# A change to a kernel

A Trainium2 kernel in raw Bass. Each change is traced through the code before it is run; then its result is given, and at the end why.

## The inputs

From the reference program:

~~~python
kernel_name = 'mk_adaln_d1_jaxref_r8_0cb672'
_drawn_inputs = setup_inputs
def setup_inputs(seed: int=0):
    np.random.seed(seed)
    _w = jnp.asarray
    def _L0_attn_setup():
        import jax, jax.numpy as jnp
        import numpy as np
        HEADS = 8
        BLOCK = 32
        key = jax.random.key(seed)
        ks = jax.random.split(key, 4)
        b, n, d, f = (4, 512, 128, 128)
        x = jax.random.normal(ks[0], (b, n, d), dtype=jnp.float32)
        w_qkv = jax.random.normal(ks[1], (3 * d, d), dtype=jnp.float32) * d ** (-0.5)
        w_out = jax.random.normal(ks[2], (d, d), dtype=jnp.float32) * d ** (-0.5)
        b_out = jnp.zeros((d,), dtype=jnp.float32)
        proj = jax.random.normal(ks[3], (HEADS, d // HEADS, f), dtype=jnp.float32) * (d // HEADS) ** (-0.5)
        return {'x': x, 'w_qkv': w_qkv, 'w_out': w_out, 'b_out': b_out, 'proj': proj}
    _L0_attn_in = _L0_attn_setup()
    def _L0_ffn_setup():
        import jax, jax.numpy as jnp
        import numpy as np
        E, D, F, GATE_DIM = (8, 128, 512, 16)
        B, T = (2, 256)
        key = jax.random.key(seed)
        ks = jax.random.split(key, 7)
        s = 0.02
        return {'hidden_states': jax.random.normal(ks[0], (B, T, D), dtype=jnp.float32), 'w_red': jax.random.normal(ks[1], (D, GATE_DIM), dtype=jnp.float32) * s, 'wg': jax.random.normal(ks[2], (E, GATE_DIM), dtype=jnp.float32), 'w1': jax.random.normal(ks[3], (E, D, F), dtype=jnp.float32) * s, 'b1': jax.random.normal(ks[4], (E, F), dtype=jnp.float32) * s, 'w2': jax.random.normal(ks[5], (E, F, D), dtype=jnp.float32) * s, 'b2': jax.random.normal(ks[6], (E, D), dtype=jnp.float32) * s}
    _L0_ffn_in = _L0_ffn_setup()
    _L0_c = _w((lambda *s: np.random.randn(*s).astype(np.float32) * 0.05)(4, 128))
    _L0_wmod = _w((lambda *s: np.random.randn(*s).astype(np.float32) * 0.05)(128, 6 * 128) * 128 ** (-0.5))
    _d = {'L0_attn_x': _L0_attn_in['x'], 'L0_attn_w_qkv': _L0_attn_in['w_qkv'], 'L0_attn_w_out': _L0_attn_in['w_out'], 'L0_attn_b_out': _L0_attn_in['b_out'], 'L0_attn_proj': _L0_attn_in['proj'], 'L0_ffn_w_red': _L0_ffn_in['w_red'], 'L0_ffn_wg': _L0_ffn_in['wg'], 'L0_ffn_w1': _L0_ffn_in['w1'], 'L0_ffn_b1': _L0_ffn_in['b1'], 'L0_ffn_w2': _L0_ffn_in['w2'], 'L0_ffn_b2': _L0_ffn_in['b2'], 'L0_c': _L0_c, 'L0_wmod': _L0_wmod}
    _x0 = _d['L0_attn_x']
    _d['L0_attn_x'] = jax.random.normal(jax.random.fold_in(jax.random.key(seed), 1), (4, 1024, 128), dtype=_x0.dtype)
    del _x0
    return _d
def setup_inputs(seed=0):
    import zlib
    import numpy as np
    out = dict(_drawn_inputs(seed))
    spreads = {'L0_attn_b_out': (0.0, 0.341)}
    factors = {'L0_attn_proj': 8.0,
     'L0_ffn_w_red': 8.0,
     'L0_ffn_wg': 8.0,
     'L0_ffn_w1': 8.0,
     'L0_ffn_b1': 8.0,
     'L0_ffn_w2': 8.0,
     'L0_ffn_b2': 23.641}
    for name, (base, spread) in spreads.items():
        noise = np.random.default_rng([zlib.crc32(name.encode()), seed]).standard_normal(out[name].shape)
        drawn = base * np.exp(spread * noise) if base else spread * noise
        out[name] = jnp.asarray(drawn.astype(out[name].dtype))
    for name, factor in factors.items():
        out[name] = (out[name] * factor).astype(out[name].dtype)
    return out
~~~

## The kernel

This version passes the check below. Parts that the changes do not touch are left out, as marked.

~~~python
from contextlib import ExitStack
import concourse.bass as bass
from concourse import mybir
P = 128
ALU = mybir.AluOpType
ACT = mybir.ActivationFunctionType
AX = mybir.AxisListType
F32 = mybir.dt.float32
F32R = mybir.dt.float32r
# ... lines 10 to 20 stand in the diff
    GT = TG * P
    NG = T // GT
    GB_ = N // GT
    BLK = 32
    NC = P // BLK
    VW = HD + 1
    HH = H // 2
# ... lines 28 to 31 left out
    RING = 6
    WHOLE = SLOTS // RING * RING
# ... lines 34 to 39 stand in the diff
    sorted_rows = nc.dram_tensor("sorted_rows", [DUMMY + P, R], F32, kind="Internal").ap()
    ctx = ExitStack()
    with ctx:
        def sb(name, shape, dt=F32):
            return ctx.enter_context(nc.sbuf_tensor(name, shape, dt))
# ... lines 45 to 57 stand in the diff
        wmod_sb = sb("wmod_sb", [P, 6 * D])
        cT = sb("cT", [P, B])
        ecT = sb("ecT", [P, B])
        siluT = sb("siluT", [P, B])
        silu_bc = sb("silu_bc", [P, B, P])
        modT = sb("modT", [P, 2, NG])
# ... lines 64 to 70 stand in the diff
        wg_n = sb("wg_n", [E, 4])
        wg_u = sb("wg_u", [E, GD])
# ... lines 73 to 77 left out
        ident = sb("ident", [P, P])
        before = sb("before", [P, P], BF16)
# ... lines 80 to 88 left out
        neg_half = sb("neg_half", [P, TG])
        ln1_rs = sb("ln1_rs", [P, TG])
# ... lines 91 to 98 stand in the diff
        a_sb = sb("a_sb", [P, 2, HH, TG, BLK])
        vbd = sb("vbd", [P, TG, H, NC, VW])
# ... lines 101 to 156 left out
        y2 = sb("y2", [P, 2, D])
        yo = sb("yo", [P, RING, D])
# ... lines 159 to 176 stand in the diff
        s_neg = sem("s_neg"); s_xb = sem("s_xb"); s_rec = sem("s_rec"); s_gbs = sem("s_gbs"); s_scat = sem("s_scat")
# ... lines 178 to 184 stand in the diff
        f_out = [sem(f"f_out{b}") for b in range(RING)]
        block = ctx.enter_context(nc.Block())
        def pad_region(eng, e):
            row = eng.value_load(carry_i[0:1, e:e + 1], min_val=e * REGION, max_val=e * REGION + T)
# ... lines 189 to 203 stand in the diff
            sp.dma_start(by_expert[:, :, 0:F], w1.rearrange("e d f -> d e f")).then_inc(l_exp, 16)
            sp.dma_start(w2_sb[:, :].rearrange("p (e c d) -> p e c d", e=E, c=FC),
                         w2.rearrange("e (c p) d -> p e c d", p=P)).then_inc(l_exp, 16)
            sp.dma_start(b1_cols[:, :], b1_t).then_inc(l_exp, 16)
            sp.dma_start(by_expert[:, :, F:F + D], b2.rearrange("(a e) f -> a e f", a=1).partition_broadcast(P)).then_inc(l_exp, 16)
            sp.wait_ge(c_dve, 1)
            sp.dma_start(sorted_rows[DUMMY:DUMMY + P, :], pad_rec[:, :]).then_inc(s_tail, 16)
            def copy_record(g, first):
                sp.wait_ge(s_h2, g + 1)
                sp.sem_inc(seq_sp, 1)
                if not first:
                    sp.wait_ge(s_scat, 16 * TG * g)
                sp.dma_start(rec[:, :, 0:D], h2m[:, :, :]).then_inc(s_rec, 16)
                sp.dma_start(rec[:, :, D:2 * D], x2[:, :, :]).then_inc(s_rec, 16)
# ... lines 218 to 227 left out
            def load_slot(s, b):
                row = sp.value_load(row_i[0:1, bass.ds(s, 1)], min_val=0, max_val=DUMMY)
                sp.dma_start(rin[:, b, :], sorted_rows[bass.ds(row, P), :]).then_inc(f_in[b], 16)
            def reload_slot(s, b):
                sp.wait_ge(f_yd, s - RING + 1)
                load_slot(s, b)
            for s, row in enumerate(first_rows):
                sp.dma_start(rin[:, s, :], sorted_rows[bass.ds(row, P), :]).then_inc(f_in[s], 16)
# ... lines 236 to 241 left out
        def _(pool):
            g_ = nc.gpsimd
# ... lines 244 to 249 stand in the diff
            g_.iota(slot_no[:, :], [[1, SLOTS]], base=0, channel_multiplier=0, allow_small_or_imprecise_dtypes=True)
            g_.iota(rev[:, :], [[-1, E]], base=E, channel_multiplier=0, allow_small_or_imprecise_dtypes=True)
            g_.iota(ids[:, :], [[P, NT]], base=0, channel_multiplier=1,
                    allow_small_or_imprecise_dtypes=True).then_inc(c_pool, 1)
            pool.wait_ge(c_pool, 4)
            g_.affine_select(out=ident[:, :], in_=ident[:, :], compare_op=ALU.not_equal, fill=1.0,
                             base=0, pattern=[[-1, P]], channel_multiplier=1).then_inc(c_pool, 1)
            g_.affine_select(out=before[:, :], in_=ones_b[:, :], compare_op=ALU.is_gt, fill=0.0,
                             base=0, pattern=[[1, P]], channel_multiplier=-1).then_inc(c_pool, 1)
            g_.affine_select(out=blk_mask[:, :, :], in_=blk_mask[:, :, :], compare_op=ALU.is_ge, fill=0.0,
                             base=0, pattern=[[-BLK, NC], [0, VW]], channel_multiplier=1).then_inc(c_pool, 1)
# ... lines 261 to 273 stand in the diff
            def norm1_apply(g):
                pool.wait_ge(l_x, 16)
                pool.wait_ge(s_ln1, 3 * g + 3)
                rsqrt(ln1_rs[:, :], ln1_ve[:, :], s_rs1)
                g_.tensor_tensor(xc[:, :, :], x_all[:, bass.ds(g * TG, TG), :], ln1_mv[:, :, 0:1].broadcast_to([P, TG, D]),
                                 ALU.subtract).then_inc(s_xc, 1)
                pool.wait_ge(s_rs1, g + 1)
                pool.wait_ge(s_xc, g)
                pool.wait_ge(s_xt, g)
                g_.tensor_tensor(xn[:, :, :], xc[:, :, :], ln1_rs[:, :].unsqueeze(2).broadcast_to([P, TG, D]),
                                 ALU.mult).then_inc(s_xn, 1)
            pool.wait_ge(s_ln1, 3)
# ... lines 286 to 296 stand in the diff
                pool.wait_ge(s, value)
                pool.sem_inc(seq_pool, 1)
            def residual_base(g, first):
                pool.wait_ge(l_x, 16)
                pool.wait_ge(l_x0, 16)
                pool.wait_ge(set_bout, 1)
                if not first:
# ... lines 304 to 313 stand in the diff
                g_.tensor_tensor(h2[:, :, :], h2[:, :, :], ln2_rs[:, :].unsqueeze(2).broadcast_to([P, TG, D]), ALU.mult).then_inc(s_nm, 1)
                pool.wait_ge(s_nm, g + 1)
# ... lines 316 to 318 left out
                g_.tensor_tensor(h2m[:, :, :], h2[:, :, :], mod_bc[:, bass.ds(g // GB_, 1), 1, :].broadcast_to([P, TG, D]),
                                 ALU.add).then_inc(s_h2, 1)
            def build_scale(g, first):
# ... lines 322 to 327 left out
                g_.tensor_copy(to[:, :, 3 * D:3 * D + 1], ids[:, bass.ds(g * TG, TG)].unsqueeze(2)).then_inc(s_ids, 1)
# ... lines 329 to 343 left out
            def step(g, nxt=False, prev=False, prev2=False, prev3=False, firstp=False, firstp2=False):
                if prev2:
                    norm2_scale(g - 2, firstp2)
                if prev3:
                    scatter(g - 3)
                if prev:
                    residual_base(g - 1, firstp)
                if nxt:
                    norm1_apply(g + 1)
# ... lines 353 to 360 stand in the diff
                    build_scale(g - 2, firstp2)
# ... lines 362 to 368 stand in the diff
            step(3, nxt=True, prev=True, prev2=True, prev3=True)
            with pool.Fori(4, NG - 1) as g:
# ... lines 371 to 392 left out
                pool.wait_ge(f_out[b], 16 * ((SLOTS - b + RING - 1) // RING))
        @block.scalar
# ... lines 395 to 405 stand in the diff
                between()
# ... lines 407 to 424 stand in the diff
                act.wait_ge(s_v, g + 1)
                if not first:
                    act.wait_ge(s_vbd, g)
                nc.scalar.copy(vals[:, :, :, :].rearrange("p t h d -> p (t h d)"), t_ps).then_inc(s_vs, 1)
            def keep_h2T(g):
                act.wait_ge(s_h2t, g + 1)
                nc.scalar.copy(h2T[:, :, :].rearrange("p t d -> p (t d)"), t_ps if is_last(g) else m_ps).then_inc(s_h2ts, 1)
            def keep_logits(g):
# ... lines 433 to 435 left out
                nc.scalar.copy(lg_sb[:, :, :].rearrange("p t e -> p (t e)"), (ps[:, 6, :] if is_last(g) else m_ps)[:, 0:TG * E]).then_inc(s_lgs, 1)
            def gate_exp(g):
                act.wait_ge(s_lgd, g + 1)
                nc.scalar.activation(lge[:, :, :], lgd[:, :, :], ACT.Exp).then_inc(s_ex, 1)
# ... lines 440 to 473 stand in the diff
                gate_exp(g)
            act.wait_ge(s_table, 1)
# ... lines 476 to 478 left out
            def keep_in(s, b):
                act.wait_ge(f_t, s + 1)
                nc.scalar.copy(sT[:, b, :], ps[:, 2 + b, 0:P]).then_inc(f_ts, 1)
            def gelu(s, b):
                e = act.value_load(exp_i[0:1, bass.ds(s, 1)], min_val=0, max_val=E - 1)
                for j in range(FC // 2):
                    act.wait_ge(f_h, 2 * s + j + 1)
                    for i in range(2):
                        c_ = 2 * j + i
# ... lines 488 to 502 left out
        def _(pe):
            mm = nc.tensor.matmul
            def keep_busy(n, bank):
                for _ in range(n):
# ... lines 507 to 517 stand in the diff
                    pe.wait_ge(s_vs, g)
# ... lines 519 to 535 stand in the diff
                else:
# ... lines 537 to 575 stand in the diff
                for t in range(TG):
                    for q in range(HH):
                        last = mm(o_ps[q * BLK:(q + 1) * BLK, t * NC * VW:(t + 1) * NC * VW], a_sb[:, half, q, t, :],
                                  vbd[:, t, half * HH + q, :, :].rearrange("p c d -> p (c d)"), start=True, stop=True)
                last.then_inc(s_av, 1)
            def project_out(g, bank=m_ps):
                pe.wait_ge(s_ot, g + 1)
                pe.wait_ge(set_wog, 1)
                for t in range(TG):
                    last = mm(bank[:, t * P:(t + 1) * P], oT[:, t, :], wo_g[:, bass.ds(g // GB_, 1), :].rearrange("p a d -> p (a d)"),
# ... lines 586 to 596 stand in the diff
                for t in range(TG):
                    last = nc.tensor.transpose(bank[:, t * P:(t + 1) * P], h2m_of(g)[:, t, :], ident[:, :])
# ... lines 599 to 604 left out
            def rank(g):
                pe.wait_ge(s_pick, g + 1)
                for t in range(TG):
                    for u in range(t + 1):
                        mm(m_ps[:, t * E:(t + 1) * E], before[:, :] if u == t else ones_b[:, :], pick[:, u, :],
                           start=(u == 0), stop=(u == t))
# ... lines 611 to 619 stand in the diff
                        gate(g - 2)
                    if h == 5 and prev:
                        if prev2:
                            pe.wait_ge(s_lgs, g - 1)
                        project_out(g - 1)
# ... lines 625 to 634 stand in the diff
                        if h == 5:
                            setup_turns()
                        if h == 7:
                            setup_gate()
                    if h == 0 and prev:
                        if isinstance(g, int) and g == 1:
                            pe.wait_ge(set_gate, 1)
                        apply_values(g - 1, 0, isinstance(g, int) and g == 1)
                    if h == 2 and prev2:
                        if not (isinstance(g, int) and g == 2):
                            pe.wait_ge(s_pos, g - 2)
                        pe.wait_ge(s_x2, g - 1)
# ... lines 647 to 663 stand in the diff
            project_out(NG - 1, t_ps)
            gate(NG - 2)
            pe.wait_ge(s_lgs, NG - 1)
# ... lines 667 to 673 left out
            def turn_in(s, b, k):
                pe.wait_ge(f_in[b], 16 * (k + 1))
                nc.tensor.transpose(ps[:, 2 + b % 2, 0:P], rin[:, b, 0:D], ident[:, :]).then_inc(f_t, 1)
            def hidden(s, b):
                pe.wait_ge(f_w, s + 1)
                pe.wait_ge(f_ts, s + 1)
                for j in range(FC // 2):
                    for i in range(2):
                        c_ = 2 * j + i
# ... lines 683 to 719 left out
        def _(dve):
# ... lines 721 to 732 left out
            def norm1_moments(g):
                dve.wait_ge(s_ln1, 3 * g + 1)
                dve.sem_inc(seq_dve, 1)
                for t in range(TG):
                    last = v.bn_aggr(ln1_mv[:, t, :], ln1_st[:, t, :])
                last.then_inc(s_ln1, 1)
# ... lines 739 to 749 stand in the diff
            dve.wait_ge(c_exp, 1)
            v.tensor_scalar(ecT[:, :], ecT[:, :], 1.0, None, ALU.add).then_inc(c_dve, 1)
            dve.wait_ge(c_dve, 2)
            v.reciprocal(ecT[:, :], ecT[:, :]).then_inc(c_dve, 1)
            dve.wait_ge(c_dve, 3)
            v.tensor_tensor(siluT[:, :], cT[:, :], ecT[:, :], ALU.mult).then_inc(set_silu, 1)
            dve.wait_ge(s_rs1, 1)
# ... lines 757 to 784 stand in the diff
            v.tensor_copy(vbd[:, :, :, :, HD:VW].rearrange("p t h c o -> p (t h) (c o)"),
                          blk_mask[:, :, 0].unsqueeze(1).broadcast_to([P, TG * H, NC])).then_inc(c_dve, 1)
            def setup_rows(b):
                dve.wait_ge(p_rows, b + 1)
# ... lines 789 to 796 stand in the diff
                dve.wait_ge(c_wg, 2)
                v.tensor_scalar(wg_n[:, 1:2], wg_n[:, 0:1], 1e-8, None, ALU.max).then_inc(c_wg, 1)
            def setup_wg():
                dve.wait_ge(c_wgr, 1)
                v.tensor_scalar(wg_u[:, :], wg_sb[:, :], wg_n[:, 2:3], None, ALU.mult).then_inc(set_wg, 1)
            rows = mod_bc[:, :, 0:4:3, :]
            def setup_mod_a():
                dve.wait_ge(set_rows, B)
# ... lines 805 to 809 left out
            def setup_mod_b():
# ... lines 811 to 814 left out
                for j in range(2):
                    last = v.scalar_tensor_tensor(out=rows[:, :, j, :], in0=signs[:, :, j, :], scalar=-1.0, in1=mags[:, :, j, :],
                                                  op0=ALU.add, op1=ALU.mult)
# ... lines 818 to 836 stand in the diff
                    dve.wait_ge(s_av, 2 * g)
                last = v.tensor_scalar(vbd[:, :, :, c, 0:HD].rearrange("p t h d -> p (t h) d"),
# ... lines 839 to 843 left out
            def normalise_sum(g, half):
                dve.wait_ge(s_av, 2 * g + half + 1)
                v.tensor_scalar(den[:, :], o3[:, :, HD], 1e-8, None, ALU.add).then_inc(s_nrm, 1)
            def normalise_inverse(g, half):
                dve.wait_ge(s_nrm, 2 * (2 * g + half) + 1)
                v.reciprocal(rden[:, :], den[:, :]).then_inc(s_nrm, 1)
            def normalise_out(g, half):
                dve.wait_ge(s_nrm, 2 * (2 * g + half) + 2)
# ... lines 852 to 933 left out
            def step(g, prev, prev2, nxt, first=False, firstp=False, firstp2=False):
                for h in range(H):
# ... lines 936 to 976 left out
                    if h == 4:
# ... lines 978 to 983 left out
                        if prev2:
                            route_first(g - 2)
# ... lines 986 to 992 stand in the diff
                        if prev:
                            norm2_stats(g - 1)
                        if prev2:
# ... lines 996 to 1001 stand in the diff
                        if prev:
# ... lines 1003 to 1112 left out
def kernel(**inputs):
# ... lines 1114 to 1116 left out
    nc = bacc.Bacc("TRN2", target_bir_lowering=False, num_devices=1)
# ... lines 1118 to 1125 stand in the diff
        args.append(nc.dram_tensor(f"in_{name}", a.shape, mybir.dt.from_np(a.dtype), kind="ExternalInput").ap())
    shape = inputs["L0_attn_x"].shape
# ... lines 1128 to 1131 left out
~~~

## The check

Each version is built for the chip and then run in the instruction-level simulator with its race detector on. The run must end, and the outputs must be finite and agree with the reference within bounds. A version can fail by a data race, a semaphore race, a deadlock, NaN or inf, wrong values, a read of memory that it has not written, or a refusal by the build. The simulator fills memory that was never written with NaN and refuses most reads of bytes that still belong to an earlier tile.

## Change 1, to the kernel above

~~~diff
--- before.py
+++ after.py
@@ -10,11 +10,11 @@
 BF16 = mybir.dt.bfloat16
 I32 = mybir.dt.int32
 EPS = 1e-5
-def adaln_kernel(nc, x, w_qkv, w_out, b_out, proj, w_red, wg, w1, b1_t, w2, b2, c_cols, wmod, out):
+def adaln_kernel(nc, x, w_qkvT, w_outT, b_out, proj, w_redT, wg, w1, b1_t, w2, b2, c_cols, wmod, out):
     B, N, D = x.shape
     H, HD, FEAT = proj.shape
     E, _, F = w1.shape
-    GD = w_red.shape[1]
+    GD = w_redT.shape[0]
     T = B * N
     NT = T // P
     TG = 4
@@ -34,6 +34,8 @@
     HEAD = RING - 1
     BODY = HEAD + (SLOTS - 1 - HEAD) // RING * RING
     R = 3 * D + 1
+    PAIRS = ((0, 2), (1, 3), (4, 6), (5, 7))
+    NP_ = len(PAIRS)
     assert D == P and FEAT == P and H * HD == P and HH == NC and 2 * HD == BLK
     xf = x.rearrange("b n d -> (b n) d")
     of = out.rearrange("b n d -> (b n) d")
@@ -45,13 +47,13 @@
         def sem(name):
             return ctx.enter_context(nc.semaphore(name))
         x_all = sb("x_all", [P, NT, D])
-        wqkv_sb = sb("wqkv_sb", [P, 3, D])
-        proj_bd = sb("proj_bd", [P, H, FEAT])
-        mix_hi = sb("mix_hi", [P, 2, H, FEAT], F32R)
-        mix_lo = sb("mix_lo", [P, 2, H, FEAT], F32R)
-        wvT = sb("wvT", [P, P])
-        wo_sb = sb("wo_sb", [P, P])
-        wo_perm = sb("wo_perm", [P, P])
+        wqkvT = sb("wqkvT", [P, 3, D])
+        proj_sb = sb("proj_sb", [P, FEAT])
+        own = sb("own", [P, H])
+        parity = sb("parity", [P, 2])
+        proj_m = sb("proj_m", [P, 2, FEAT])
+        proj_hi = sb("proj_hi", [P, 2, FEAT], F32R)
+        proj_lo = sb("proj_lo", [P, 2, FEAT], F32R)
         woT = sb("woT", [P, P])
         wo_g = sb("wo_g", [P, B, P])
         bout_bc = sb("bout_bc", [P, D])
@@ -64,7 +66,6 @@
         mod_bc = sb("mod_bc", [P, B, 4, D])
         signs = sb("signs", [P, B, 2, D])
         mags = sb("mags", [P, B, 2, D])
-        wred_sb = sb("wred_sb", [P, GD])
         wredT = sb("wredT", [GD, P])
         wg_sb = sb("wg_sb", [E, GD])
         wg_sq = sb("wg_sq", [E, GD])
@@ -91,8 +92,8 @@
         xc = sb("xc", [P, TG, D])
         xn = sb("xn", [P, TG, D])
         hT = sb("hT", [P, GT])
-        hT_hi = sb("hT_hi", [P, 2, GT], F32R)
-        hT_lo = sb("hT_lo", [P, 2, GT], F32R)
+        qk_hi = sb("qk_hi", [P, 2, 2, GT], F32R)
+        qk_lo = sb("qk_lo", [P, 2, 2, GT], F32R)
         vals = sb("vals", [P, TG, H, HD])
         ebuf = sb("ebuf", [P, 2, 2, GT])
         phi = sb("phi", [P, 4, 2, GT])
@@ -159,18 +160,18 @@
         tok = sb("tok", [P, RING], I32)
         ps = ctx.enter_context(nc.psum_tensor("ps", [P, 8, 512], F32))
         x_ps = [ps[:, 2 * i:2 * i + 2, :] for i in range(2)]
-        a_ps = ps[:, 4, 0:GT // NC]
+        a_ps = ps[:, 4, 0:2 * (GT // NC)]
         t_ps = ps[:, 5, :]
         o_ps = ps[:, 6, 0:TG * NC * VW]
         h_ps = [ps[:, 4 * i:4 * i + 2, :] for i in range(2)]
         m_ps = ps[:, 7, :]
         l_attn = sem("l_attn"); l_mod = sem("l_mod"); l_c = sem("l_c"); l_gate = sem("l_gate"); l_x0 = sem("l_x0"); l_x = sem("l_x")
         l_exp = sem("l_exp")
-        c_pool = sem("c_pool"); c_dve = sem("c_dve"); c_mix = sem("c_mix"); c_exp = sem("c_exp"); set_silu = sem("set_silu")
-        p_mix = sem("p_mix"); p_cols = sem("p_cols"); p_wv = sem("p_wv"); p_rows = sem("p_rows"); p_turn = sem("p_turn"); p_gate = sem("p_gate")
-        set_khi = sem("set_khi"); set_mix = sem("set_mix"); set_cols = sem("set_cols"); set_wv = sem("set_wv"); set_rows = sem("set_rows")
+        c_pool = sem("c_pool"); c_dve = sem("c_dve"); c_own = sem("c_own"); c_proj = sem("c_proj"); c_exp = sem("c_exp"); set_silu = sem("set_silu")
+        p_cols = sem("p_cols"); p_rows = sem("p_rows"); p_turn = sem("p_turn"); p_gate = sem("p_gate")
+        set_proj = sem("set_proj"); set_cols = sem("set_cols"); set_rows = sem("set_rows")
         set_mod = sem("set_mod"); c_mod = sem("c_mod"); set_turn = sem("set_turn"); set_gate = sem("set_gate"); set_wg = sem("set_wg")
-        set_perm = sem("set_perm"); c_wg = sem("c_wg"); c_wgr = sem("c_wgr"); set_wog = sem("set_wog"); set_bout = sem("set_bout")
+        c_wg = sem("c_wg"); c_wgr = sem("c_wgr"); set_wog = sem("set_wog"); set_bout = sem("set_bout")
         s_x = sem("s_x"); s_a = sem("s_a"); s_av = sem("s_av"); s_y = sem("s_y"); s_xt = sem("s_xt")
         s_v = sem("s_v"); s_h2t = sem("s_h2t"); s_lg = sem("s_lg"); s_rk = sem("s_rk")
         s_exp = sem("s_exp"); s_asb = sem("s_asb"); s_ht = sem("s_ht"); s_h2ts = sem("s_h2ts"); s_ex = sem("s_ex")
@@ -178,7 +179,7 @@
         s_phi = sem("s_phi"); s_ln1 = sem("s_ln1"); s_xn = sem("s_xn"); s_vbd = sem("s_vbd"); s_nrm = sem("s_nrm")
         s_on = sem("s_on"); s_ot = sem("s_ot"); s_x2 = sem("s_x2"); s_ln2 = sem("s_ln2"); s_h2 = sem("s_h2")
         s_rt = sem("s_rt"); s_pick = sem("s_pick"); s_sc = sem("s_sc"); s_lgd = sem("s_lgd"); s_ps = sem("s_ps"); s_pos = sem("s_pos")
-        s_hi = sem("s_hi"); s_lo = sem("s_lo"); s_vs = sem("s_vs"); s_nh = sem("s_nh"); s_lgs = sem("s_lgs"); s_ids = sem("s_ids"); s_xc = sem("s_xc"); s_nm = sem("s_nm"); s_gs = sem("s_gs"); s_pr = sem("s_pr"); f_s = sem("f_s"); seq_pool = sem("seq_pool"); seq_dve = sem("seq_dve"); seq_sp = sem("seq_sp"); s_rs1 = sem("s_rs1"); s_rs2 = sem("s_rs2"); s_tab = sem("s_tab"); s_cr = sem("s_cr"); s_table = sem("s_table"); s_tail = sem("s_tail")
+        s_qk = sem("s_qk"); s_hi = sem("s_hi"); s_lo = sem("s_lo"); s_vs = sem("s_vs"); s_nh = sem("s_nh"); s_lgs = sem("s_lgs"); s_ids = sem("s_ids"); s_xc = sem("s_xc"); s_nm = sem("s_nm"); s_gs = sem("s_gs"); s_pr = sem("s_pr"); f_s = sem("f_s"); seq_pool = sem("seq_pool"); seq_dve = sem("seq_dve"); seq_sp = sem("seq_sp"); s_rs1 = sem("s_rs1"); s_rs2 = sem("s_rs2"); s_tab = sem("s_tab"); s_cr = sem("s_cr"); s_table = sem("s_table"); s_tail = sem("s_tail")
         f_in = [sem(f"f_in{b}") for b in range(RING)]
         f_t = sem("f_t"); f_table = sem("f_table"); f_ts = sem("f_ts"); f_w = sem("f_w"); f_h = sem("f_h"); f_g = sem("f_g")
         f_y = sem("f_y"); f_yd = sem("f_yd");
@@ -189,15 +190,15 @@
             eng.dma_start(sorted_rows[bass.ds(row, P), :], pad_rec[:, :]).then_inc(s_tail, 16)
         @block.sync
         def _(sp):
-            sp.dma_start(wqkv_sb[:, :, :], w_qkv.rearrange("(j r) d -> r j d", j=3)).then_inc(l_attn, 16)
-            sp.dma_start(proj_bd[:, 0, :], proj.rearrange("h k f -> (h k) f")).then_inc(l_attn, 16)
             xt = xf.rearrange("(t p) d -> p t d", p=P)
             sp.dma_start(x_all[:, 0:TG, :], xt[:, 0:TG, :]).then_inc(l_x0, 16)
             sp.dma_start(cT[:, :], c_cols).then_inc(l_c, 16)
             sp.dma_start(wmod_sb[:, :], wmod).then_inc(l_mod, 16)
-            sp.dma_start(wo_sb[:, :], w_out).then_inc(l_gate, 16)
+            sp.dma_start(proj_sb[:, :], proj.rearrange("h k f -> (h k) f")).then_inc(l_attn, 16)
+            sp.dma_start(wqkvT[:, :, :], w_qkvT.rearrange("d (j r) -> d j r", j=3)).then_inc(l_attn, 16)
+            sp.dma_start(woT[:, :], w_outT).then_inc(l_gate, 16)
             sp.dma_start(bout_bc[:, :], b_out.rearrange("(a d) -> a d", a=1).partition_broadcast(P)).then_inc(l_gate, 16)
-            sp.dma_start(wred_sb[:, :], w_red).then_inc(l_gate, 16)
+            sp.dma_start(wredT[:, :], w_redT).then_inc(l_gate, 16)
             sp.dma_start(wg_sb[:, :], wg).then_inc(l_gate, 16)
             sp.dma_start(x_all[:, TG:NT, :], xt[:, TG:NT, :]).then_inc(l_x, 16)
             by_expert = w1b2[:, :].rearrange("p (e f) -> p e f", e=E)
@@ -244,6 +245,7 @@
             g_.memset(ident[:, :], 0.0).then_inc(c_pool, 1)
             g_.memset(ones_b[:, :], 1.0).then_inc(c_pool, 1)
             g_.memset(blk_mask[:, :, :], 1.0).then_inc(c_pool, 1)
+            g_.memset(own[:, :], 1.0).then_inc(c_own, 1)
             g_.memset(neg_half[:, :], -0.5)
             g_.iota(tiles128[:, :], [[P, NT]], base=0, channel_multiplier=0, allow_small_or_imprecise_dtypes=True)
             g_.iota(region0[:, :], [[REGION, E]], base=0, channel_multiplier=0, allow_small_or_imprecise_dtypes=True)
@@ -261,13 +263,12 @@
             pool.wait_ge(c_pool, 7)
             g_.affine_select(out=blk_mask[:, :, :], in_=blk_mask[:, :, :], compare_op=ALU.is_ge, fill=0.0,
                              base=BLK - 1, pattern=[[BLK, NC], [0, VW]], channel_multiplier=-1).then_inc(c_pool, 1)
-            pool.wait_ge(l_attn, 32)
-            g_.affine_select(out=proj_bd[:, 1:H, :], in_=proj_bd[:, 0:1, :].broadcast_to([P, H - 1, FEAT]),
-                             compare_op=ALU.is_ge, fill=0.0, base=-HD,
-                             pattern=[[-HD, H - 1], [0, FEAT]], channel_multiplier=1).then_inc(c_pool, 1)
-            pool.wait_ge(c_pool, 9)
-            g_.affine_select(out=proj_bd[:, :, :], in_=proj_bd[:, :, :], compare_op=ALU.is_ge, fill=0.0,
-                             base=HD - 1, pattern=[[HD, H], [0, FEAT]], channel_multiplier=-1).then_inc(c_pool, 1)
+            pool.wait_ge(c_own, 1)
+            g_.affine_select(out=own[:, :], in_=own[:, :], compare_op=ALU.is_ge, fill=0.0,
+                             base=0, pattern=[[-HD, H]], channel_multiplier=1).then_inc(c_own, 1)
+            pool.wait_ge(c_own, 2)
+            g_.affine_select(out=own[:, :], in_=own[:, :], compare_op=ALU.is_ge, fill=0.0,
+                             base=HD - 1, pattern=[[HD, H]], channel_multiplier=-1).then_inc(c_own, 1)
             def rsqrt(out, in_, done):
                 n = in_.shape[0]
                 g_.tensor_tensor(out, in_, neg_half[0:n, 0:in_.shape[1]], ALU.pow).then_inc(done, 1)
@@ -286,11 +287,10 @@
             rsqrt(ln1_rs[:, :], ln1_ve[:, :], s_rs1)
             def setup_rows():
                 pool.wait_ge(set_mod, 1)
-                pool.wait_ge(set_turn, 1)
+                pool.wait_ge(l_gate, 64)
                 g_.tensor_tensor(wo_g[:, :, :], woT[:, :].unsqueeze(1).broadcast_to([P, B, P]), mod_bc[:, :, 0, :],
                                  ALU.mult).then_inc(set_wog, 1)
                 pool.wait_ge(set_wog, 1)
-                pool.wait_ge(l_gate, 64)
                 g_.tensor_tensor(mod_bc[:, :, 0, :], mod_bc[:, :, 0, :],
                                  bout_bc[:, :].unsqueeze(1).broadcast_to([P, B, D]), ALU.mult).then_inc(set_bout, 1)
             def wait_then(s, value):
@@ -304,10 +304,6 @@
                     pool.wait_ge(s_x2, g)
                 g_.tensor_tensor(xb[:, :, :], x_all[:, bass.ds(g * TG, TG), :],
                                  mod_bc[:, bass.ds(g // GB_, 1), 0, :].broadcast_to([P, TG, D]), ALU.add).then_inc(s_xb, 1)
-            def split_lo(g):
-                pool.wait_ge(s_hi, g + 1)
-                g_.tensor_tensor(hT_lo[:, bass.ds(g % 2, 1), :].rearrange("p a n -> p (a n)"), hT[:, :],
-                                 hT_hi[:, bass.ds(g % 2, 1), :].rearrange("p a n -> p (a n)").bitcast(F32), ALU.subtract).then_inc(s_lo, 1)
             def norm2_scale(g, first):
                 pool.wait_ge(s_rs2, g + 1)
                 pool.wait_ge(s_nh, g + 1)
@@ -353,8 +349,6 @@
                 if isinstance(g, int) and g == 0:
                     pool.wait_ge(c_wg, 3)
                     rsqrt(wg_n[:, 2:3], wg_n[:, 1:2], c_wgr)
-                if nxt:
-                    split_lo(g + 1)
                 if isinstance(g, int) and g == 0:
                     setup_rows()
                 if prev2:
@@ -362,7 +356,6 @@
                 if prev:
                     pool.wait_ge(s_ln2, 3 * g)
                     rsqrt(ln2_rs[:, :], ln2_ve[:, :], s_rs2)
-            split_lo(0)
             step(0, nxt=True)
             step(1, nxt=True, prev=True, firstp=True)
             step(2, nxt=True, prev=True, prev2=True, firstp2=True)
@@ -395,11 +388,8 @@
         def _(act):
             act.wait_ge(l_c, 16)
             nc.scalar.activation(ecT[:, :], cT[:, :], ACT.Exp, scale=-1.0).then_inc(c_exp, 1)
-            def keep_mix_k(i):
-                act.wait_ge(p_mix, 2 * i + 2)
-                nc.scalar.copy(mix_hi[:, 1, 4 * i:4 * i + 4, :].rearrange("p h f -> p (h f)"), ps[:, 2 * i + 1, :]).then_inc(set_khi, 1)
-            def exp_head(g, h, between):
-                act.wait_ge(s_x, 2 * (H * g + h + 1))
+            def exp_unit(g, h, between):
+                act.wait_ge(s_x, H * g + h + 1)
                 if not (isinstance(g, int) and g == 0 and h < 2):
                     act.wait_ge(s_phi, 2 * (H * g + h - 1))
                 nc.scalar.activation(ebuf[:, h % 2, :, :], x_ps[h % 2], ACT.Relu, scale=-1.0).then_inc(s_neg, 1)
@@ -407,18 +397,23 @@
                 act.wait_ge(s_neg, H * g + h + 1)
                 for j in range(2):
                     nc.scalar.activation(ebuf[:, h % 2, j, :], ebuf[:, h % 2, j, :], ACT.Exp, scale=-1.0).then_inc(s_exp, 1)
-            def keep_a(g, h, first):
-                act.wait_ge(s_a, H * g + h + 1)
-                if h % HH == 0 and not first:
-                    act.wait_ge(s_av, 2 * g + h // HH - 1)
-                nc.scalar.copy(a_sb[:, h // HH, h % HH, :, :], a_ps.rearrange("p (t s) -> p t s", t=TG)).then_inc(s_asb, 1)
+            def keep_a(g, k, first):
+                act.wait_ge(s_a, NP_ * g + k + 1)
+                if k % 2 == 0 and not first:
+                    act.wait_ge(s_av, 2 * g + k // 2 - 1)
+                nc.scalar.copy(a_sb[:, k // 2, k % 2:HH:2, :, :],
+                               a_ps.rearrange("p (i t s) -> p i t s", i=2, t=TG)).then_inc(s_asb, 1)
+            def keep_qk_hi(g, j, first):
+                act.wait_ge(s_qk, 2 * g + j + 1)
+                if not first:
+                    act.wait_ge(s_x, H * (g - 1) - 1 + j)
+                nc.scalar.copy(qk_hi[:, bass.ds(g % 2, 1), j, :].rearrange("p a n -> p (a n)"), t_ps).then_inc(s_hi, 1)
             def keep_hT(g, first):
                 act.wait_ge(s_xt, g + 1)
                 if first:
                     act.wait_ge(set_cols, 1)
                 else:
                     act.wait_ge(s_v, g)
-                    act.wait_ge(s_lo, g)
                 nc.scalar.activation(hT[:, :], t_ps, ACT.Identity, bias=modT[:, 0, bass.ds(g, 1)],
                                      scale=modT[:, 1, bass.ds(g, 1)]).then_inc(s_ht, 1)
             def keep_v(g, first):
@@ -440,34 +435,35 @@
             def step(g, now, prev, prev2, nxt, first=False, first2=False):
                 for h in range(H):
                     def older():
-                        if h < 2 and prev:
-                            keep_a(g - 1, h + 6, first2)
-                        if h >= 2 and now:
-                            keep_a(g, h - 2, first)
+                        if h == 1 and prev:
+                            keep_a(g - 1, 3, first2)
+                        if h >= 3 and h % 2 == 1 and now:
+                            keep_a(g, (h - 3) // 2, first)
                     if h == 3 and prev2:
                         keep_h2T(g - 2)
                     if h == 4 and prev2:
                         keep_logits(g - 2)
                     if now:
-                        exp_head(g, h, older)
+                        exp_unit(g, h, older)
                     else:
                         older()
                     if h == 0 and now:
                         keep_v(g, first)
                     if h == 5 and prev2:
                         gate_exp(g - 2)
-                    if h == 5 and nxt:
+                    if h == 4 and nxt:
                         keep_hT(g + 1, False)
-            keep_mix_k(0)
+                    if h >= 5 and h < 7 and nxt:
+                        keep_qk_hi(g + 1, h - 5, first)
             keep_hT(0, True)
-            keep_mix_k(1)
+            keep_qk_hi(0, 0, True)
+            keep_qk_hi(0, 1, True)
             step(0, True, False, False, True, first=True)
             step(1, True, True, False, True, first2=True)
             with act.Fori(2, NG - 1) as g:
                 step(g, True, True, True, True)
             step(NG - 1, True, True, True, False)
-            keep_a(NG - 1, H - 2, False)
-            keep_a(NG - 1, H - 1, False)
+            keep_a(NG - 1, NP_ - 1, False)
             for g in (NG - 2, NG - 1):
                 keep_h2T(g)
                 keep_logits(g)
@@ -507,11 +503,7 @@
                     mm(bank, ones_b[:, :], ones_b[:, :].unsqueeze(1).broadcast_to([P, 4, P]), start=True, stop=True)
             pe.wait_ge(c_pool, 2)
             keep_busy(11, m_ps)
-            pe.wait_ge(c_pool, 10)
-            pe.wait_ge(l_attn, 32)
-            def fold(j, i):
-                mm(ps[:, 2 * i + j, :], wqkv_sb[:, j, :], proj_bd[:, 4 * i:4 * i + 4, :].rearrange("p h f -> p (h f)"),
-                   start=True, stop=True).then_inc(p_mix, 1)
+            pe.wait_ge(c_pool, 8)
             def turn_xn(g, first):
                 pe.wait_ge(s_xn, g + 1)
                 if not first:
@@ -519,17 +511,21 @@
                 for t in range(TG):
                     last = nc.tensor.transpose(t_ps[:, t * P:(t + 1) * P], xn[:, t, :], ident[:, :])
                 last.then_inc(s_xt, 1)
-            fold(0, 0)
-            fold(1, 0)
             pe.wait_ge(set_silu, 1)
             pe.wait_ge(l_mod, 16)
             for j in range(2):
                 last = mm(ps[:, 6, 8 * j:8 * j + B], wmod_sb[:, j * D:(j + 1) * D], siluT[:, :], start=True, stop=True)
             last.then_inc(p_cols, 1)
             turn_xn(0, True)
-            fold(0, 1)
-            fold(1, 1)
-            nc.tensor.transpose(ps[:, 4, 0:P], wqkv_sb[:, 2, :], ident[:, :]).then_inc(p_wv, 1)
+            def project_in(g, j):
+                if j == 0:
+                    pe.wait_ge(s_ht, g + 1)
+                else:
+                    pe.wait_ge(s_lo, 2 * g + 1)
+                mm(t_ps, wqkvT[:, j, :], hT[:, :], start=True, stop=True).then_inc(s_qk, 1)
+            pe.wait_ge(l_attn, 32)
+            project_in(0, 0)
+            project_in(0, 1)
             def setup_rows(b):
                 if b == 0:
                     pe.wait_ge(set_silu, 2)
@@ -537,39 +533,38 @@
                     pe.wait_ge(set_rows, b)
                 mm(m_ps, silu_bc[:, b, :], wmod_sb[:, 2 * D:6 * D], start=True, stop=True).then_inc(p_rows, 1)
             def setup_turns():
-                pe.wait_ge(set_perm, 1)
-                pe.wait_ge(l_gate, 64)
-                nc.tensor.transpose(ps[:, 6, 0:P], wo_perm[:, :], ident[:, :])
-                nc.tensor.transpose(ps[0:GD, 6, P:2 * P], wred_sb[:, :], ident[:, :])
                 pe.wait_ge(set_wg, 1)
                 nc.tensor.transpose(ps[0:GD, 6, 2 * P:2 * P + E], wg_u[:, :], ident[0:E, 0:E]).then_inc(p_turn, 1)
             def setup_gate():
                 pe.wait_ge(set_turn, 1)
+                pe.wait_ge(l_gate, 64)
                 mm(ps[:, 6, 0:E], wredT[:, :], wgT[:, :], start=True, stop=True).then_inc(p_gate, 1)
-            def feats(g, h):
-                if h == 0:
-                    pe.wait_ge(s_lo, g + 1)
+            def feats(g, h, par):
+                j, heads = h % 2, PAIRS[h // 2]
+                if h < 2:
+                    pe.wait_ge(s_lo, 2 * g + j + 1)
                 if isinstance(g, int) and g == 0 and h < 2:
-                    pe.wait_ge(set_mix, h + 1)
-                hi, lo = (part[:, bass.ds(g % 2, 1), :].rearrange("p a n -> p (a n)") for part in (hT_hi, hT_lo))
-                for j in range(2):
-                    if not (isinstance(g, int) and g == 0 and h < 2):
-                        pe.wait_ge(s_phi, 2 * (H * g + h) - 3 + j)
-                    mm(x_ps[h % 2][:, j, :], mix_lo[:, j, h, :], hi, start=True, stop=False)
-                    mm(x_ps[h % 2][:, j, :], mix_hi[:, j, h, :], lo, start=False, stop=False)
-                    mm(x_ps[h % 2][:, j, :], mix_hi[:, j, h, :], hi, start=False, stop=True).then_inc(s_x, 1)
-            def scores(g, h):
-                pe.wait_ge(s_phi, 2 * (H * g + h + 1))
-                if not (isinstance(g, int) and g == 0 and h == 0):
-                    pe.wait_ge(s_asb, H * g + h)
-                for t in range(TG):
-                    for c_ in range(NC):
-                        at = t * P + c_ * BLK
-                        last = mm(a_ps[c_ * BLK:(c_ + 1) * BLK, t * BLK:(t + 1) * BLK],
-                                  phi[:, h % 4, 1, at:at + BLK], phi[:, h % 4, 0, at:at + BLK], start=True, stop=True)
+                    pe.wait_ge(set_proj, 1)
+                else:
+                    pe.wait_ge(s_phi, 2 * (H * g + h) - 2)
+                for wt, mv, first, last in ((proj_lo, qk_hi, True, False), (proj_hi, qk_lo, False, False), (proj_hi, qk_hi, False, True)):
+                    for i, head in enumerate(heads):
+                        at = slice((head // 2) * BLK, (head // 2 + 1) * BLK)
+                        done = mm(x_ps[h % 2][:, i, :], wt[at, head % 2, :], mv[at, par, j, :], start=first, stop=last)
+                done.then_inc(s_x, 1)
+            def scores(g, k):
+                pe.wait_ge(s_phi, 2 * (H * g + 2 * k + 2))
+                if not (isinstance(g, int) and g == 0 and k == 0):
+                    pe.wait_ge(s_asb, NP_ * g + k)
+                for i in range(2):
+                    for t in range(TG):
+                        for c_ in range(NC):
+                            at = t * P + c_ * BLK
+                            last = mm(a_ps[c_ * BLK:(c_ + 1) * BLK, i * P + t * BLK:i * P + (t + 1) * BLK],
+                                      phi[:, k % 2 * 2 + i, 1, at:at + BLK], phi[:, k % 2 * 2 + i, 0, at:at + BLK], start=True, stop=True)
                 last.then_inc(s_a, 1)
             def apply_values(g, half, first):
-                pe.wait_ge(s_asb, H * g + HH * (half + 1))
+                pe.wait_ge(s_asb, NP_ * g + 2 * (half + 1))
                 pe.wait_ge(s_vbd, g + 1)
                 if not first:
                     pe.wait_ge(s_on, 2 * g + half)
@@ -586,11 +581,9 @@
                               start=True, stop=True)
                 last.then_inc(s_y, 1)
             def values(g):
-                if isinstance(g, int) and g == 0:
-                    pe.wait_ge(set_wv, 1)
-                pe.wait_ge(s_ht, g + 1)
+                pe.wait_ge(s_lo, 2 * g + 2)
                 for t in range(TG):
-                    last = mm(t_ps[:, t * P:(t + 1) * P], hT[:, t * P:(t + 1) * P], wvT[:, :], start=True, stop=True)
+                    last = mm(t_ps[:, t * P:(t + 1) * P], hT[:, t * P:(t + 1) * P], wqkvT[:, 2, :], start=True, stop=True)
                 last.then_inc(s_v, 1)
             def turn_h2(g, bank=m_ps):
                 pe.wait_ge(s_h2, g + 1)
@@ -611,9 +604,9 @@
                 for t in range(TG):
                     last = mm(m_ps[:, TG * E:(TG + 1) * E], ones_b[:, :], pick[:, t, :], start=(t == 0), stop=(t == TG - 1))
                 last.then_inc(s_rk, 1)
-            def step(g, prev, prev2, nxt):
+            def step(g, par, prev, prev2, nxt):
                 for h in range(H):
-                    feats(g, h)
+                    feats(g, h, par)
                     if h == 0:
                         values(g)
                     if h == 3 and prev2:
@@ -625,10 +618,10 @@
                     if h == 7 and prev2:
                         pe.wait_ge(s_x2, g)
                         rank(g - 2)
-                    if h < 2 and prev:
-                        scores(g - 1, h + 6)
-                    if h >= 2:
-                        scores(g, h - 2)
+                    if h == 1 and prev:
+                        scores(g - 1, 3)
+                    if h >= 3 and h % 2 == 1:
+                        scores(g, (h - 3) // 2)
                     if isinstance(g, int) and g == 0:
                         if h < B:
                             setup_rows(h)
@@ -647,17 +640,24 @@
                         turn_h2(g - 2)
                     if h == 2 and prev:
                         apply_values(g - 1, 1, False)
+                    if h == 4 and nxt:
+                        turn_xn(g + 1, False)
                     if h == 5 and nxt:
-                        turn_xn(g + 1, False)
-            step(0, False, False, True)
-            step(1, True, False, True)
-            with pe.Fori(2, NG - 1) as g:
-                step(g, True, True, True)
-            step(NG - 1, True, True, False)
-            for half in range(2):
-                scores(NG - 1, H - 2 + half)
-                keep_busy(5, x_ps[0][:, 0, :])
-                apply_values(NG - 1, half, False)
+                        project_in(g + 1, 0)
+                    if h == 6 and nxt:
+                        project_in(g + 1, 1)
+            step(0, 0, False, False, True)
+            step(1, 1, True, False, True)
+            step(2, 0, True, True, True)
+            with pe.Fori(3, NG - 2, 2) as g:
+                step(g, 1, True, True, True)
+                step(g + 1, 0, True, True, True)
+            step(NG - 1, 1, True, True, False)
+            apply_values(NG - 1, 0, False)
+            keep_busy(5, x_ps[0][:, 0, :])
+            scores(NG - 1, NP_ - 1)
+            keep_busy(5, x_ps[0][:, 0, :])
+            apply_values(NG - 1, 1, False)
             pe.wait_ge(s_pos, NG - 2)
             turn_h2(NG - 2)
             keep_busy(4, x_ps[0][:, 0, :])
@@ -739,11 +739,10 @@
             def norm1_variance(g):
                 dve.wait_ge(s_ln1, 3 * g + 2)
                 v.tensor_scalar(ln1_ve[:, :], ln1_mv[:, :, 1], EPS, None, ALU.add).then_inc(s_ln1, 1)
-            def split_hi(g, first):
-                dve.wait_ge(s_ht, g + 1)
-                if not first:
-                    dve.wait_ge(s_x, 2 * H * (g - 1))
-                v.tensor_copy(hT_hi[:, bass.ds(g % 2, 1), :].rearrange("p a n -> p (a n)"), hT[:, :]).then_inc(s_hi, 1)
+            def split_lo(g, j):
+                dve.wait_ge(s_hi, 2 * g + j + 1)
+                v.tensor_tensor(qk_lo[:, bass.ds(g % 2, 1), j, :].rearrange("p a n -> p (a n)"), t_ps,
+                                qk_hi[:, bass.ds(g % 2, 1), j, :].rearrange("p a n -> p (a n)").bitcast(F32), ALU.subtract).then_inc(s_lo, 1)
             norm1_stats(0, range(TG), True)
             norm1_moments(0)
             norm1_variance(0)
@@ -757,28 +756,22 @@
             for t in range(TG):
                 last = v.tensor_scalar(xn[:, t, :], x_all[:, t, :], ln1_mv[:, t, 0:1], ln1_rs[:, t:t + 1], ALU.subtract, ALU.mult)
             last.then_inc(s_xn, 1)
-            def split_mix(j, i, part):
-                at = slice(4 * i, 4 * i + 4)
-                hi, lo = (m[:, j, at, :].rearrange("p h f -> p (h f)") for m in (mix_hi, mix_lo))
-                if part == "hi":
-                    return v.tensor_copy(hi, ps[:, 2 * i + j, :])
-                return v.tensor_tensor(lo, ps[:, 2 * i + j, :], hi.bitcast(F32), ALU.subtract)
-            for i in range(2):
-                dve.wait_ge(p_mix, 2 * i + 1)
-                split_mix(0, i, "hi").then_inc(c_mix, 1)
-                dve.wait_ge(c_mix, i + 1)
-                split_mix(0, i, "lo")
-                if i == 0:
-                    dve.wait_ge(p_cols, 1)
-                    v.tensor_copy(modT[:, 0, :].rearrange("p (b r) -> p b r", b=B), ps[:, 6, 0:B].unsqueeze(2).broadcast_to([P, B, GB_]))
-                    v.tensor_scalar(modT[:, 1, :].rearrange("p (b r) -> p b r", b=B), ps[:, 6, 8:8 + B].unsqueeze(2).broadcast_to([P, B, GB_]),
-                                    1.0, None, ALU.add).then_inc(set_cols, 1)
-                dve.wait_ge(set_khi, i + 1)
-                split_mix(1, i, "lo").then_inc(set_mix, 1)
-                if i == 0:
-                    split_hi(0, True)
-            dve.wait_ge(p_wv, 1)
-            v.tensor_copy(wvT[:, :], ps[:, 4, 0:P]).then_inc(set_wv, 1)
+            dve.wait_ge(p_cols, 1)
+            v.tensor_copy(modT[:, 0, :].rearrange("p (b r) -> p b r", b=B), ps[:, 6, 0:B].unsqueeze(2).broadcast_to([P, B, GB_]))
+            v.tensor_scalar(modT[:, 1, :].rearrange("p (b r) -> p b r", b=B), ps[:, 6, 8:8 + B].unsqueeze(2).broadcast_to([P, B, GB_]),
+                            1.0, None, ALU.add).then_inc(set_cols, 1)
+            dve.wait_ge(c_own, 3)
+            v.tensor_reduce(parity[:, :], own[:, :].rearrange("p (q r) -> p r q", r=2), AX.X, ALU.add).then_inc(c_proj, 1)
+            dve.wait_ge(c_proj, 1)
+            dve.wait_ge(l_attn, 32)
+            v.tensor_tensor(proj_m[:, :, :], proj_sb[:, :].unsqueeze(1).broadcast_to([P, 2, FEAT]),
+                            parity[:, :].unsqueeze(2).broadcast_to([P, 2, FEAT]), ALU.mult).then_inc(c_proj, 1)
+            dve.wait_ge(c_proj, 2)
+            v.tensor_copy(proj_hi[:, :, :], proj_m[:, :, :]).then_inc(c_proj, 1)
+            dve.wait_ge(c_proj, 3)
+            v.tensor_tensor(proj_lo[:, :, :], proj_m[:, :, :], proj_hi[:, :, :].bitcast(F32), ALU.subtract).then_inc(set_proj, 1)
+            split_lo(0, 0)
+            split_lo(0, 1)
             dve.wait_ge(set_silu, 1)
             v.tensor_copy(silu_bc[:, :, :], siluT[:, :].unsqueeze(2).broadcast_to([P, B, P])).then_inc(set_silu, 1)
             v.tensor_copy(carry[:, :], region0[:, :]).then_inc(s_cr, 1)
@@ -789,8 +782,6 @@
                 v.tensor_copy(mod_bc[:, b, :, :].rearrange("p j d -> p (j d)"), m_ps).then_inc(set_rows, 1)
             def setup_norms():
                 dve.wait_ge(l_gate, 64)
-                v.tensor_copy(wo_perm[:, :].rearrange("p (q s d) -> p s q d", q=HH, s=2),
-                              wo_sb[:, :].rearrange("p (s q d) -> p s q d", q=HH, s=2)).then_inc(set_perm, 1)
                 v.tensor_tensor(wg_sq[:, :], wg_sb[:, :], wg_sb[:, :], ALU.mult).then_inc(c_wg, 1)
                 dve.wait_ge(c_wg, 1)
                 v.tensor_reduce(wg_n[:, 0:1], wg_sq[:, :], AX.X, ALU.add).then_inc(c_wg, 1)
@@ -818,19 +809,18 @@
                 last.then_inc(set_mod, 1)
             def setup_turns():
                 dve.wait_ge(p_turn, 1)
-                v.tensor_copy(woT[:, :], ps[:, 6, 0:P])
-                v.tensor_copy(wredT[:, :], ps[0:GD, 6, P:2 * P])
                 v.tensor_copy(wgT[:, :], ps[0:GD, 6, 2 * P:2 * P + E]).then_inc(set_turn, 1)
             def setup_gate():
                 dve.wait_ge(p_gate, 1)
                 v.tensor_copy(w_gate[:, :], ps[:, 6, 0:E]).then_inc(set_gate, 1)
             def features(g, h):
-                if not (isinstance(g, int) and g == 0 and h < 4):
-                    dve.wait_ge(s_a, H * g + h - 3)
-                for j in range(2):
-                    dve.wait_ge(s_exp, 2 * (H * g + h) + j + 1)
-                    v.scalar_tensor_tensor(out=phi[:, h % 4, j, :], in0=x_ps[h % 2][:, j, :], scalar=0.0,
-                                           in1=ebuf[:, h % 2, j, :], op0=ALU.max, op1=ALU.add).then_inc(s_phi, 1)
+                k = h // 2
+                if not (isinstance(g, int) and g == 0 and k < 2):
+                    dve.wait_ge(s_a, NP_ * g + k - 1)
+                for i in range(2):
+                    dve.wait_ge(s_exp, 2 * (H * g + h) + i + 1)
+                    v.scalar_tensor_tensor(out=phi[:, k % 2 * 2 + i, h % 2, :], in0=x_ps[h % 2][:, i, :], scalar=0.0,
+                                           in1=ebuf[:, h % 2, i, :], op0=ALU.max, op1=ALU.add).then_inc(s_phi, 1)
             def keep_values(g, c, first):
                 dve.wait_ge(s_vs, g + 1)
                 if not first:
@@ -986,7 +976,7 @@
                     if h == 5 and prev:
                         residual(g - 1)
                     if h == 5 and nxt:
-                        split_hi(g + 1, False)
+                        split_lo(g + 1, 0)
                     if h == 6:
                         if prev2:
                             score_sum(g - 2)
@@ -996,6 +986,8 @@
                             score_inverse(g - 2, firstp2)
                         if prev:
                             norm2_moments(g - 1)
+                    if h == 6 and nxt:
+                        split_lo(g + 1, 1)
                     if h == 7:
                         if prev2:
                             position_rows(g - 2)
@@ -1118,8 +1110,10 @@
     arrays, args = {}, []
     for name in _INS:
         a = np.ascontiguousarray(inputs[name])
-        if name == "L0_c":
+        if name in ("L0_c", "L0_attn_w_qkv", "L0_ffn_w_red"):
             a = np.ascontiguousarray(a.T)
+        if name == "L0_attn_w_out":
+            a = np.ascontiguousarray(a.T.reshape(2, 4, 16, P).transpose(1, 0, 2, 3).reshape(P, P))
         if name == "L0_ffn_b1":
             a = np.ascontiguousarray(a.reshape(a.shape[0], -1, P).transpose(2, 0, 1).reshape(P, -1))
         arrays[f"in_{name}"] = a
~~~

### Trace

1. The hunks in order.
 - Signature: weights arrive transposed and `GD = w_redT.shape[0]`. `PAIRS` and `NP_` (4) are new.
 - Buffers: `proj_bd`, the mix buffers, `wvT`, `wo_sb`, `wo_perm`, `wred_sb` and the hT splits go. `wqkvT`, `proj_sb`, `own`, `parity`, `proj_m`, `proj_hi/lo` and `qk_hi/lo` come.
 - PSUM: `a_ps` (bank 4) doubles to 256 columns.
 - Semaphores: `c_own`, `c_proj`, `set_proj`, `s_qk` come; the mix, wv and perm ones go.
 - SP: other DMA order, direct loads of `woT`, `wredT`, `wqkvT`.
 - Pool: `own` mask; `split_lo` and the `set_turn` wait removed.
 - ACT: `exp_unit`, `keep_a` by pair, `keep_qk_hi`, `keep_hT` at h 4.
 - PE: `project_in`, row-tiled `feats`, `scores` by pair, `turn_xn` at h 4, two steps per loop trip, new tail.
 - DVE: `proj` masking, `split_lo`, `features` by pair.
 - Host: transposes and a permutation of w_out.

2. Layout. w_qkv transposed is [128, 384], so `wqkvT[:, j, :]` is [d, r], and `project_in` gives q^T or k^T in `t_ps`, 512 fp32 columns, one bank. `values` multiplies hT slices by `wqkvT[:, 2, :]`, giving [token, r]. The old path made woT rows (q s d) from (s q d). The host line reshapes `a.T` to (2,4,16,P) and transposes (1,0,2,3), the same order. w_red transposed is [16,128], matching `wredT`.

3. Mask. `own[p,h]` survives for p-16h >= 0 and 15-p+16h >= 0. Reducing "p (q r) -> p r q" over q gives 1 where the head's parity is r. For head 3, `at` is 32:64, holding heads 2 and 3; parity 1 keeps rows 48 to 63. `proj_hi/lo` chain through `c_proj` 1, 2, 3 and then `set_proj`. `c_own` reaches 3 on Pool, with waits between the in-place selects.

4. Row tiles. Could two row tiles share a bank? The Trainium skill's PSUM page forbids different row tiles in one bank together. Pair (0,2) uses tiles 0 and 1 into `x_ps[h % 2][:, 0]` and `[:, 1]`, different banks; (4,6) uses tiles 2 and 3 in the same way. Unit h+2 returns to those banks only after `s_phi >= 2*(H*g+h)-2`, both features of unit h-2 with h the new unit. Each bank's three products begin with start=True and no other group is open there. Bases 0, 32, 64, 96 are legal.

5. `t_ps` handoff. turn_xn(g+1) waits `s_vs` >= g+1. keep_hT waits `s_xt`, and project_in(.,0) waits `s_ht`. ACT copies hi and increments `s_hi`; DVE subtracts and increments `s_lo`. project_in(.,1) waits 2g+1 and values waits 2g+2. No two engines hold bank 5 unordered. hT is rewritten after `s_v` for the previous group, which lies behind both projections on PE.

6. `qk_hi` reuse. Group 2, j=0 waits s_x >= 8*1-1 = 7: unit 6 of group 0 is the last q reader. j=1 waits 8. Group 1 uses slot 1 for the first time and skips the wait. `qk_lo` is written after `s_hi`, so it inherits the order. PE parity: 0, 1, 0, then Fori(3, 6, 2) gives g = 3 and 5 with parity 1 and g+1 = 4 and 6 with parity 0, then 7 with parity 1. With NG = 8 every group is covered once.

7. phi and a. Slots `k % 2 * 2 + i`; reuse waits `s_a >= 4g+k-1`, the count after scores(g,k-2). For g=1, k=1 it is 4, scores(0,3), issued on PE at h 1 of step 1, before features(1,2) is needed. `keep_a` writes q = k%2 and k%2+2, matching the pair's heads. k=0 waits s_av >= 2g-1 and k=2 waits 2g, the earlier readers of that half. apply_values waits 4g+2 and 4g+4, which agree. `a_ps` reuse waits `s_asb >= 4g+k`.

8. Does a middle step, g=3, deadlock? PE h 3 issues scores(3,0), which ACT's h 3 `older` takes. PE h 4 turns xn(4); ACT h 4 makes hT(4). PE h 5 projects q; ACT h 5 copies it after exp unit 5; DVE h 5 subtracts. PE h 6 needs s_lo >= 9, that subtraction; then ACT and DVE h 6 finish k. Each wait points to an earlier place. turn_xn at h 4 needs the norm1 variance of the next group from DVE no later than its h 4. Those calls are left out; the old h 5 split sits after them, so nothing printed contradicts it.

9. Setup. l_attn totals 32 and l_gate 64, each waited for in full. c_pool now ends at 8, and PE waits for 8. The vbd initialisation reads `blk_mask`, formerly ordered through `p_mix`; now `p_cols` comes from PE after its c_pool 8 wait, so the order is kept. Bank 6: `wg_u`'s transpose waits `set_wg`, which DVE raises after it read the modulation columns. wo_g reads `woT` after l_gate 64. The setup_gate product waits for both wgT and wredT.

10. Removed Pool waits. `split_lo` used to tie Pool to `s_hi` before build_scale and the ln2 rsqrt. The rsqrt has its own `s_ln2` wait. Reuse of ln1_mv by DVE against Pool's read stays ordered: DVE's split_lo wait leads back through s_hi, s_qk, s_ht, s_xt to s_xn. Most of build_scale is left out.

11. Tail. After step 7 come apply_values(7, 0) and `keep_busy(5, x_ps[0][:, 0, :])`, before scores(7,3). Bank 0 still holds unit 6 of group 7 until s_phi reaches 125. feats(7,7) and scores(7,2) wait only for 124. The old order had scores(7,6) wait for 126 first. What else orders it? apply_values waits `s_vbd` >= 8, the end of the four `keep_values` chunks of group 7. Those need s_av >= 14, which PE reaches at h 2 of that step, so they come at h 2 or later. If the last chunk follows features(7,6), the bank is free. The placement is left out. With one chunk per h beginning at 3 or 4 it ends at 6 or 7. rank(5)'s `s_pick` wait may cover it too. Not shown as a fault.

12. Space falls: mix and proj_bd give back about 20 KiB against 8 KiB more for qk. F32R outputs come from copy and subtract, as the mix split had.

13. Nothing printed fails with certainty. The riskiest new access is the tail's keep_busy write of bank 0, closed by `pe.wait_ge(s_vbd, g + 1)` if the last chunk lies behind features(7,6). If not, the outcome would be a data race. The forecast is a pass, with that reserve.

Verdict before the run: it passes the check (chance of passing: 68 in 100).

### Result

The version failed with a data race.

~~~text
PsumBankConflict: PSUM bank conflict (core 0): PE WRITE(ps) and the earlier Activation READ(ps) both use PSUM bank 0, partitions 0-31, and nothing orders them: the earlier instruction is Activation instruction #268 and engine PE is only synchronized with Activation instructions through #266.
Prior Instruction I-1205 : ACT Activation wait:S[s_phi]>=122 out=[dt.float32@ebuf_set:[[2048, 128], [1, 1024]]] in=[dt.float32@ps_set:[[4096, 128], [1, 1024]], 0, -1, 0] func=ActivationFunctionType.Relu  update:S[s_neg]++1
Current Instruction I-3532 :  PE Matmult out=[dt.float32@ps_set:[[4096, 128], [1, 512]]] in=[dt.bfloat16@ones_b_set:[[128, 128], [0, 4], [1, 128]], dt.bfloat16@ones_b_set:[[128, 128], [1, 128]]] start_tensor_calc=True stop_tensor_calc=True tile_size=(128, 128) tile_position=(0, 0) 
~~~

## Trying a fix

Step 11 found it. The Activation Relu with `s_phi` >= 122 is unit 6 of group 7 reading banks 0 and 1; the PE Matmult from `ones_b` is the tail's first `keep_busy`, moved before `scores(NG - 1, NP_ - 1)`. It needs `s_phi` >= 126 first.

~~~diff
--- before.py
+++ after.py
@@ -655,4 +655,5 @@
             step(NG - 1, 1, True, True, False)
             apply_values(NG - 1, 0, False)
+            pe.wait_ge(s_phi, 2 * (H * NG - 1))
             keep_busy(5, x_ps[0][:, 0, :])
             scores(NG - 1, NP_ - 1)
~~~

Count 126 follows both features of unit 6, which wait for both exps, which wait for the Relu through `s_neg`, so both engines have finished with bank 0. `features(7, 6)` needs only `s_a` >= 30, already issued, so no deadlock arises. The second `keep_busy` follows the wait for 128 in `scores`. The remaining risk is a second fault in the left-out later phase, which this early stop may have hidden. Chance of passing: 86 in 100.

The patched version passed the check.

The pass confirms that the added wait orders the filler after the Relu; the patched version was not run on a chip. It cures the fault and keeps the reordering, giving up only the filler's safe overlap with the second feature of unit 6, which reads bank 1. "It needs `s_phi` >= 126 first" asks one too many: 125 frees bank 0, as step 11 says. "`features(7, 6)` needs only `s_a` >= 30" omits its `s_exp` waits for 125 and 126. The place of the `features` calls is in lines left out, so the printed code alone does not show that the added wait cannot deadlock; the patched run ended, which does.

## Why change 1 failed

A matmul must not write a PSUM bank in a 32-partition quadrant that another engine may be reading or writing at the same time, nor overwrite values still to be read, even if nobody uses its result. Before the change `scores(NG - 1, H - 2 + half)` stood ahead of each filler, and its wait for `s_phi` >= 126 at half 0 covered the last readers of bank 0.

A run on a chip can go wrong too. The Trainium skill's PSUM page says a TensorE write meeting a ScalarE read there raises `PSUM_COLLISION`, and the read mostly returns wrong data.

The trace in hindsight. Step 11 went wrong, and step 13 built the forecast on it. It named the right line, bank and race, counted 124 against the needed 125, and then asked what else might order the write. It answered with `pe.wait_ge(s_vbd, g + 1)` and a supposed placement of the `keep_values` chunks under which the last "ends at 6 or 7", with `s_pick` as a second hope. The `s_vbd` wait is printed, but the placement that would make it cover the bank is not, and the step closed as "Not shown as a fault".

The printed code gave the better weight: the change moves the filler ahead of the last `scores` and adds no wait for bank 0. The printed DVE lines for h 5 and h 6 hold no `keep_values` call either, though lines 936 to 976 of that step are left out, so they do not settle its place. The run settled it against the hope. The other counts rechecked, among them `s_lo` 9, `s_a` 4 and `s_av` 14, agree with the code.

To carry over. When a reordering moves any write of a PSUM bank, a filler matmul's included, ahead of another call, check whether that call's wait was what freed the bank, and recount the remaining waits against the bank's last reader.
